# A change to a kernel

A Trainium2 kernel in Tile. Each change is traced through the code before it is run; then its result is given, and at the end why.

## The inputs

From the reference program:

~~~python
kernel_name = 'mk_gnn_ffn_d4_gnn_r32_202eb6'
~~~

The reference program's inputs, by name, type and shape:

~~~text
x: float32 [3125, 256]
src: int32 [50000]
dst: int32 [50000]
L0_gnn_W: float32 [256, 256]
L0_gnn_att_src: float32 [4, 64]
L0_gnn_att_dst: float32 [4, 64]
L0_gnn_bias: float32 [256]
L0_ffn_router_w: float32 [8, 256]
L0_ffn_w1: float32 [8, 256, 256]
L0_ffn_b1: float32 [8, 256]
L0_ffn_w2: float32 [8, 256, 256]
L0_ffn_b2: float32 [8, 256]
L1_gnn_W1: float32 [256, 256]
L1_gnn_a1_src: float32 [4, 64]
L1_gnn_a1_dst: float32 [4, 64]
L1_gnn_W2: float32 [256, 256]
L1_gnn_a2_src: float32 [1, 256]
L1_gnn_a2_dst: float32 [1, 256]
L1_ffn_U_i: float32 [256, 256]
L1_ffn_V_i: float32 [256, 256]
L1_ffn_b_i: float32 [256]
L1_ffn_U_f: float32 [256, 256]
L1_ffn_V_f: float32 [256, 256]
L1_ffn_b_f: float32 [256]
L1_ffn_U_c: float32 [256, 256]
L1_ffn_V_c: float32 [256, 256]
L1_ffn_b_c: float32 [256]
L1_ffn_U_o: float32 [256, 256]
L1_ffn_V_o: float32 [256, 256]
L1_ffn_b_o: float32 [256]
L2_gnn_W1: float32 [256, 256]
L2_gnn_b1: float32 [256]
L2_gnn_W2: float32 [256, 256]
L2_gnn_b2: float32 [256]
L2_gnn_W3: float32 [256, 256]
L2_gnn_b3: float32 [256]
L2_ffn_Wr: float32 [256, 8]
L2_ffn_br: float32 [8]
L2_ffn_ln_g: float32 [8, 256]
L2_ffn_ln_b: float32 [8, 256]
L2_ffn_W1: float32 [8, 256, 1024]
L2_ffn_b1: float32 [8, 1024]
L2_ffn_W2: float32 [8, 1024, 256]
L2_ffn_b2: float32 [8, 256]
L3_gnn_W: float32 [256, 256]
L3_ffn_Wg: float32 [256, 8]
L3_ffn_bg: float32 [8]
L3_ffn_W1: float32 [8, 256, 512]
L3_ffn_b1: float32 [8, 512]
L3_ffn_W2: float32 [8, 512, 256]
L3_ffn_b2: float32 [8, 256]
~~~

## The kernel

This version passes the check below. Parts that the changes do not touch are left out, as marked.

~~~python
from contextlib import ExitStack
import concourse.bass as bass
import concourse.tile as tile
from concourse import mybir
from concourse.ap import dram_disjoint_views
from concourse._compat import with_exitstack
from concourse.masks import make_identity
F32 = mybir.dt.float32
I32 = mybir.dt.int32
BF16 = mybir.dt.bfloat16
FP16 = mybir.dt.float16
AF = mybir.ActivationFunctionType
ALU = mybir.AluOpType
AX = mybir.AxisListType
PSUM = bass.MemoryType.PSUM
DRAM = bass.MemoryType.DRAM
P = 128
N = 3125
NT = 25
NP = NT * P
LAST = N - (NT - 1) * P
D = 256
KD = D // P
NH, HC = 4, 64
E = 8
EP, ET = 125, 400
DUMP = NP * NP
# ... lines 28 to 35 stand in the diff
ROUNDS = 5
SKIP = 20
TOL = 2.0**-16
EPS = 1e-5
NEG = -1.0e30
# ... lines 41 to 47 left out
class Net:
    def __init__(self, ctx, tc, w, out):
        self.tc, self.nc, self.w, self.out = tc, tc.nc, w, out
        nc = tc.nc
        const = ctx.enter_context(tc.tile_pool(name="const", bufs=1))
        dram = ctx.enter_context(tc.tile_pool(name="dram", bufs=1, space=DRAM))
# ... lines 54 to 56 left out
        self.ones = const.tile([P, P], F32, name="ones")
        nc.vector.memset(self.ones, 1.0)
        self.expo = const.tile([P, NT], F32, name="expo")
        nc.vector.memset(self.expo, -0.5)
        self.deg = const.tile([P, NT], F32, name="deg")
        self.real = const.tile([P, NT], F32, name="real")
# ... lines 63 to 69 stand in the diff
            out=self.after, in_=self.ones, compare_op=ALU.is_gt, fill=0.0, base=0,
            pattern=[[1, P]], channel_multiplier=-1,
        )
        self.ct = dram.tile([DUMP + P, 1], F32, name="ct")
        self.slot_views = dram_disjoint_views(self.slots, 8)
        self.result_views = dram_disjoint_views(self.results, 4)
        self.ctm = self.ct[0:DUMP, :].rearrange("(t p d) o -> p t (d o)", p=P, d=NP)
    def pool(self, ctx, name, bufs, **kw):
        if "space" not in kw:
            kw["reuse_waits"] = "tile"
        return ctx.enter_context(self.tc.tile_pool(name=name, bufs=bufs, **kw))
# ... lines 81 to 87 left out
    def load_row(self, pool, name, cols):
        t = pool.tile([P, cols], F32, name=name)
        self.nc.sync.dma_start(t, self.w[name].to_broadcast([P, cols]))
        return t
    def load_x(self):
# ... lines 93 to 95 left out
        for t0 in range(0, NT - 1, 6):
            rows = xin[t0 * P : (t0 + 6) * P, :]
            nc.sync.dma_start(self.x[:, t0 : t0 + 6, :], rows.rearrange("(t p) d -> p t d", p=P))
        nc.sync.dma_start(self.x[:LAST, NT - 1, :], xin[full:N, :])
    def store_x(self, t0, n):
        nc = self.nc
        whole = min(n, NT - 1 - t0)
        if whole > 0:
            rows = self.out[t0 * P : (t0 + whole) * P, :]
            nc.sync.dma_start(
                rows.rearrange("(t p) d -> p t d", p=P), self.x[:, t0 : t0 + whole, :]
# ... lines 107 to 123 stand in the diff
        def make(t0):
            mv = pool.tile([P, few, 2], F32, name=f"mv{t0}")
            rstd = pool.tile([P, few], F32, name=f"rstd{t0}")
            for j in range(few):
                st = pool.tile([P, 6], F32, name="bnst")
# ... lines 129 to 135 stand in the diff
                make(len(made) * few)
            mv, rstd = made[t // few]
            return mv[:, t % few, 0:1], rstd[:, t % few : t % few + 1]
        return of
    def normed(self, dst, src, stats, t):
        mean, rstd = stats(t)
        self.nc.vector.tensor_scalar(
            dst, src[:, t, :], mean, rstd, op0=ALU.subtract, op1=ALU.mult
        )
    def transposed(self, psum, dst, src):
# ... lines 146 to 150 left out
        return made.ins
    def in_line(self, turn, use, ahead=2):
        for t in range(NT + ahead):
            if t < NT:
                ins = turn(t)
            if t >= ahead:
                with self.tc.issue_after(ins):
                    use(t - ahead)
    def product(self, ps, xt, wt):
        for k in range(KD):
            self.nc.tensor.matmul(ps, xt[:, k, :], wt[:, k, :], start=(k == 0), stop=(k == KD - 1))
# ... lines 162 to 177 stand in the diff
            t = c.tile(shape, F32, name=name)
            nc.gpsimd.iota(
                t, pattern=pattern, base=0, channel_multiplier=channel,
                allow_small_or_imprecise_dtypes=True,
            )
            if to is None:
                return t
            short = to.tile(shape, FP16, name=name + "s")
            nc.vector.tensor_copy(short, t)
            return short
        starts = number("starts", [[WIN, 2 * HALF]])
# ... lines 189 to 197 stand in the diff
        below = c.tile(three, F32, name="below")
        nc.vector.tensor_tensor(
            below, pickf.unsqueeze(1).to_broadcast(three),
            starts[:EP, :].unsqueeze(2).to_broadcast(three), op=ALU.is_lt,
        )
        some = c.tile([EP, 2 * HALF], F32, name="some")
        nc.vector.tensor_reduce(some, below, AX.X, ALU.add)
        row = c.tile([HALF, 2], I32, name="row")
        first = c.tile([HALF, 2], F32, name="first")
        ps = psum.tile([P, 512], F32, name="tabp")
        for i in range(2):
            nc.tensor.matmul(
                ps[:HALF, i : i + 1], some[:, i * HALF : (i + 1) * HALF], self.ones[:EP, 0:1],
                start=True, stop=True,
            )
        nc.vector.tensor_scalar(
            first, ps[:HALF, :2], float(PICK), float(-PICK), op0=ALU.mult, op1=ALU.add
        )
# ... lines 216 to 229 stand in the diff
        low = c.tile(sides, F32, name="low")
        nc.vector.tensor_scalar(part, raw[:, :, :, 0], P - 1, None, op0=ALU.bitwise_and)
        nc.vector.tensor_copy(low, part)
        high = c.tile(sides, F32, name="high")
        nc.vector.tensor_scalar(part, raw[:, :, :, 0], 7, None, op0=ALU.logical_shift_right)
        nc.vector.tensor_copy(high, part)
        rel = c.tile(sides, F32, name="rel")
        nc.vector.tensor_copy(rel, raw[:, :, :, 1])
        for i in range(2):
            nc.vector.tensor_scalar(
                rel[:, i], rel[:, i], base[:, i : i + 1], None, op0=ALU.subtract
# ... lines 241 to 243 left out
        nc.vector.scalar_tensor_tensor(
            inside, rel, float(WIN), inside, op0=ALU.is_lt, op1=ALU.mult
        )
        key = c.tile(sides, F32, name="key")
        nc.vector.scalar_tensor_tensor(key, high, float(WIN), rel, op0=ALU.mult, op1=ALU.add)
        for t in (key, rel):
            nc.vector.scalar_tensor_tensor(t, t, 1.0, inside, op0=ALU.add, op1=ALU.mult)
# ... lines 251 to 257 stand in the diff
                    nc.tensor.transpose(
                        pt[:, j * HALF : (j + 1) * HALF], of[:, i, j * P : (j + 1) * P],
                        self.ident[:HALF, :HALF],
                    )
                nc.scalar.copy(
                    to[:, i * HALF : (i + 1) * HALF, :],
# ... lines 264 to 300 stand in the diff
            pr = psum.tile([P, 512], F32, name="tp")
            for j in range(n):
                nc.tensor.transpose(
                    pr[:, j * P : (j + 1) * P],
# ... lines 305 to 313 stand in the diff
            out = self.pool(ctx, "tabout", 2)
            keys = NT * WIN
            few, two = 8, 2
            block = 3 * P // WIN
            for w0 in range(0, 2 * HALF, block):
                n = min(block, 2 * HALF - w0)
                cols = out.tile([P, NT, block * WIN], F32, name="cols")
                for w in range(w0, w0 + n):
                    if w % few == 0:
                        four = [P, few // two, P, two * TILES]
                        lo = lows.tile(four, BF16, name="lo")
                        of = self.lowt[:, w : w + few, :]
                        nc.vector.tensor_tensor(
                            lo, of.rearrange("p (q two) j -> p q (two j)", two=two).unsqueeze(2)
                            .to_broadcast(four),
                            self.keys6.unsqueeze(1).to_broadcast(four), op=ALU.is_equal,
                        )
                    if w % two == 0:
                        four = [P, two, keys, TILES]
                        hi = hot.tile(four, BF16, name="hi")
                        nc.vector.tensor_tensor(
                            hi, self.keyt[:, w : w + two, :].unsqueeze(2).to_broadcast(four),
                            self.keys3.unsqueeze(1).to_broadcast(four), op=ALU.is_equal,
                        )
                    pa = acc.tile([P, 512], F32, name="pa")
                    for j in range(TILES):
                        nc.tensor.matmul(
                            pa[:, :keys], lo[:, w % few // two, :, w % two * TILES + j],
                            hi[:, w % two, :, j],
                            start=(j == 0), stop=(j == TILES - 1),
                        )
                    nc.scalar.copy(
# ... lines 346 to 351 stand in the diff
    def table_again(self):
        again = self.nc.values_load(self.left[0:1, 0:1], min_val=0, max_val=EP * ET)
        with self.tc.If(again > 0):
            self.zero_table()
            self.build_table()
    def zero_table(self):
        nc = self.nc
        with ExitStack() as ctx:
            z = self.pool(ctx, "zero", 1).tile([P, NP], F32, name="z")
# ... lines 361 to 364 left out
    def build_table(self):
        nc = self.nc
        with ExitStack() as ctx:
            c = self.pool(ctx, "edges", 1)
            wk = self.pool(ctx, "edgework", 3)
            psum = self.pool(ctx, "edgepsum", 4, space=PSUM)
            si = c.tile([EP, ET], I32, name="si")
            di = c.tile([EP, ET], I32, name="di")
            nc.sync.dma_start(si, self.w["src"].rearrange("(p t) -> p t", t=ET))
            nc.sync.dma_start(di, self.w["dst"].rearrange("(p t) -> p t", t=ET))
            before = c.tile([P, P], F32, name="before")
            nc.gpsimd.affine_select(
                out=before, in_=self.ones, compare_op=ALU.is_gt, fill=0.0, base=0,
                pattern=[[-1, P]], channel_multiplier=1,
            )
            dump = c.tile([P, 1], F32, name="dump")
            nc.gpsimd.iota(
                dump, pattern=[[0, 1]], base=DUMP, channel_multiplier=1,
# ... lines 383 to 395 left out
            for t0 in range(0, ET, 4):
                four = slice(t0, t0 + 4)
# ... lines 398 to 410 left out
                if (t0 + 4) % block == 0:
                    b = slice(t0 + 4 - block, t0 + 4)
                    first = wk.tile([EP, block], F32, name="first")
# ... lines 414 to 418 left out
            for t in range(ET):
                nc.gpsimd.indirect_dma_start(
                    out=self.ct,
                    out_offset=bass.IndirectOffsetOnAxis(ap=idx[:, t : t + 1], axis=0),
                    in_=cnt[:, t : t + 1],
                    in_offset=None,
                    compute_op=ALU.add,
                )
    def degrees(self, ctx, c, wk, di):
        nc = self.nc
        psum = self.pool(ctx, "degpsum", 1, space=PSUM)
        iota = c.tile([P, P], F32, name="iota")
        nc.gpsimd.iota(
            iota, pattern=[[1, P]], base=0, channel_multiplier=0,
# ... lines 433 to 443 left out
        pd = psum.tile([P, 512], F32, name="pd")
        eight = 8
        for t0 in range(0, ET, eight):
            hot = []
            for part, size in zip(parts, (NT, P)):
                three = [EP, eight, size]
                to = wk.tile(three, BF16, name=f"hot{size}")
# ... lines 451 to 475 left out
    def attention_weights(self, pool, name, att, nh):
# ... lines 477 to 479 left out
        for i, a in enumerate(att):
            row = self.load_row(pool, a, D)
# ... lines 482 to 495 left out
    def prepare(self, pool, psum, name, nh, hv):
# ... lines 497 to 507 left out
        pm = psum.tile([P, 512], F32, name="tp")
# ... lines 509 to 522 left out
        for t0, n in spans(5):
# ... lines 524 to 529 left out
    def sweep(self, ctx, name, nh, psum, source, target, begin, step, finish):
# ... lines 531 to 548 left out
        for i, (t0, n) in enumerate(chunks):
# ... lines 550 to 552 left out
            for s in range(NT):
                v = []
                for h in range(nh):
                    if h % two == 0:
                        pair = vpool.tile([P, two, wide * P], F32, name="v")
                    to = pair[:, h % two, :w]
# ... lines 559 to 574 left out
    def missed(self, pool, psum, name, den, need):
# ... lines 576 to 583 left out
        pc = psum.tile([P, 512], F32, name="tp")
        nc.tensor.matmul(pc[:1, :1], count, self.ones[:, 0:1], start=True, stop=True)
        return pc[:1, :1]
    def attend4(self, ctx, name, psum, hv, loops, need, done, ready=None):
        nc = self.nc
        nh = NH
        one = self.pool(ctx, name + "one", 1)
# ... lines 591 to 601 left out
        def step(acc, s, v):
            first, last, w = s == 0, s == NT - 1, v[0].shape[-1]
# ... lines 604 to 615 left out
        def finish(t0, n, acc):
            raw = one.tile([P, 3, 512], F32, name="raw")
# ... lines 618 to 620 left out
            def sums():
                pd = psum.tile([P, 4, P], F32, name="tp")
                for j in range(n):
                    nc.tensor.transpose(pd[:, j, :], raw[:, 2, j * P : (j + 1) * P], self.ident)
                den = dens[:, t0 : t0 + n, :]
                if loops:
                    nc.vector.tensor_add(den, pd[:, :n, ::32], owns[:, t0 : t0 + n, :])
                else:
                    nc.vector.tensor_copy(den, pd[:, :n, ::32])
                nc.vector.tensor_scalar(inv[:, :n, :], den, 1e-37, None, op0=ALU.max)
                nc.vector.reciprocal(inv[:, :n, :], inv[:, :n, :])
            def rows(j):
# ... lines 633 to 648 left out
            pieces = [sums]
# ... lines 650 to 659 left out
    def attend1(self, ctx, name, psum, hv, need, done):
        nc = self.nc
        one = self.pool(ctx, name + "one", 1)
# ... lines 663 to 686 left out
    def gnn0(self, experts):
        nc, x = self.nc, self.x
        with ExitStack() as ctx:
# ... lines 690 to 693 left out
            bad = c.tile([1, 1], I32, name="g0bad")
            with ExitStack() as inner:
                early = inner.enter_context(ExitStack())
                keep = self.pool(inner, "tab", 1)
                pc = self.pool(early, "g0proj", 1)
                self.load_x()
                wt = self.attention_weights(
                    pc, "L0_gnn_W", [f"L0_gnn_att_{side}" for side in ("src", "dst")], NH
                )
                work = self.pool(early, "tabwork", 1)
# ... lines 704 to 710 stand in the diff
                    xn = pw.tile([P, D], F32, name="xn")
                    self.normed(xn, x, stats, t)
                    xts[t] = pw.tile([P, KD, P], F32, name="xt")
                    xts["normed"] = nc.vector.scalar_tensor_tensor(
                        x[:, t, :], x[:, t, :], -1.0, xn, op0=ALU.add, op1=ALU.add
# ... lines 716 to 725 stand in the diff
            def done(t, num, inv):
                rows = wk.tile([P, NH, HC], F32, name="rows")
                for h in range(NH):
                    nc.scalar.mul(rows[:, h, :], num[:, h, :], inv[:, h : h + 1])
                r = rows.rearrange("p h c -> p (h c)")
# ... lines 731 to 738 left out
            with ExitStack() as inner:
                psum = self.pool(inner, "g0aps", 2, space=PSUM)
                missed = self.attend4(inner, "g0a", psum, hv, True, self.real, done, experts.front)
                nc.vector.tensor_copy(bad, missed)
                experts.plan(self.pool(inner, "g0plan", 1))
            again = nc.values_load(bad[0:1, 0:1], min_val=0, max_val=P * NT * NH)
        with self.tc.If(again > 0):
            self.load_x()
            self.gnn0_general()
            with ExitStack() as ctx:
                psum = self.pool(ctx, "g0againps", 2, space=PSUM)
                experts.begin(ctx)
                for t0, n in spans(4):
                    for piece in experts.front(psum, t0, n):
                        piece()
                experts.plan(self.pool(ctx, "g0plan2", 1))
    def gnn1(self):
# ... lines 756 to 758 left out
        with ExitStack() as ctx:
# ... lines 760 to 768 left out
            with ExitStack() as first:
# ... lines 770 to 772 left out
                with ExitStack() as inner, self.tc.using_default_side("right"):
                    pc = self.pool(inner, "g1proj", 1)
# ... lines 775 to 780 left out
                    xts = {}
                    def turn(t):
                        xn = pw.tile([P, D], F32, name="xn")
                        self.normed(xn, x, stats, t)
                        xts[t] = pw.tile([P, KD, P], F32, name="xt")
# ... lines 786 to 788 left out
                def between(t, num, inv):
                    rows = wk.tile([P, NH, HC], F32, name="rows")
# ... lines 791 to 821 left out
        for a, to in ((att[0], a_src), (att[1], a_dst)):
# ... lines 823 to 829 left out
    def attend(self, ctx, name, nh, loops, hv, scores, done):
# ... lines 831 to 835 left out
        one = self.pool(ctx, name + "one", 1)
        two = self.pool(ctx, name + "two", 2)
        accp = self.pool(ctx, name + "acc", 1, space=PSUM)
        psum = self.pool(ctx, name + "ps", 3, space=PSUM)
        for t0, n in spans(wide):
# ... lines 841 to 904 left out
            raw = one.tile([HC + 1, NH, cw], F32, name="raw")
            for h in range(NH):
                nc.scalar.copy(raw[:, h, :w], acc[h][: HC + 1, :w])
            for j in range(n):
# ... lines 909 to 917 left out
                rows = two.tile([P, NH, HC], F32, name="rows")
# ... lines 919 to 927 left out
    def gnn0_general(self):
        nc, x = self.nc, self.x
        with ExitStack() as ctx:
# ... lines 931 to 934 left out
            with ExitStack() as inner:
                pc = self.pool(inner, "gen_g0proj", 1)
# ... lines 937 to 958 left out
    def gnn1_general(self):
        nc, x = self.nc, self.x
        with ExitStack() as ctx:
# ... lines 962 to 966 left out
            with ExitStack() as first:
                c1 = self.pool(first, "gen_g1const1", 1)
                hv1, scores1 = self.layer_tiles(c1, "gen_g1a", NH)
                with ExitStack() as inner:
                    pc = self.pool(inner, "gen_g1proj", 1)
# ... lines 972 to 998 left out
        for t0, n in spans(wide):
# ... lines 1000 to 1017 left out
        for t0, n in spans(wide):
# ... lines 1019 to 1032 left out
    def gcn(self, name, weights, biases, loops, experts):
        nc, x = self.nc, self.x
        with ExitStack() as ctx:
# ... lines 1036 to 1053 left out
            else:
                experts.open_weights(0)
                experts.open_weights(1)
                some = c.tile([P, NT], F32, name="some")
# ... lines 1058 to 1063 left out
            xts = {}
            def turn(t):
                xn = wk.tile([P, D], F32, name="xn")
                self.normed(xn, x, stats, t)
                xts[t] = wk.tile([P, KD, P], F32, name="xt")
# ... lines 1069 to 1078 left out
            for i in range(len(weights) - 1):
                after = (other, last)[i].tile([P, NT, D], F32, name="hs")
# ... lines 1081 to 1105 left out
    def recurrence(self):
        nc, x = self.nc, self.x
        Q, R, NG = 4, 32, 3
        J = D // Q
        W = NG * J
        G, L = GROUPS, CHUNK
        T = G * R * L
        with ExitStack() as ctx:
# ... lines 1114 to 1117 left out
            for q in range(Q):
                row = self.w["lstm_b"][:, q].rearrange("o g j -> o (g j)")
# ... lines 1120 to 1130 left out
            ends = c.tile([P, 2, G, J], F32, name="ends")
# ... lines 1132 to 1160 left out
            with ExitStack() as inner:
# ... lines 1162 to 1173 left out
                def round_(begin=0):
                    first = wk.tile([P, 2, J], F32, name="first")
# ... lines 1176 to 1187 left out
                    def carried(g):
                        to = wk.tile([P, J], F32, name=f"hc{g}")
# ... lines 1190 to 1195 left out
                    for s in range(begin, L):
                        for g in range(G):
# ... lines 1198 to 1215 left out
                            made = nc.vector.scalar_tensor_tensor(
# ... lines 1217 to 1248 left out
                nc.vector.tensor_reduce(count, moved, AX.XYZ, ALU.add)
                pc = pst.tile([P, 512], F32, name="pc")
                nc.tensor.matmul(pc[:1, :1], count, self.ones[:, 0:1], start=True, stop=True)
                nc.vector.tensor_copy(bad, pc[:1, :1])
            moved_any = nc.values_load(bad[0:1, 0:1], min_val=0, max_val=2 * G * J * P)
            with self.tc.If(moved_any > 0):
                with ExitStack() as inner:
                    wk = self.pool(inner, "lwork2", 3)
                    psum = [self.pool(inner, f"lps2{g}", 2, space=PSUM) for g in range(G)]
                    with self.tc.For_i(0, G * R - ROUNDS + 1, 1):
                        round_()
            with ExitStack() as inner:
                hall = self.pool(inner, "lall", 1).tile([P, KD, NP], F32, name="hall")
                nc.gpsimd.memset(hall[:, :, T:], 0.0)
                for k in range(KD):
                    nc.vector.tensor_scalar(
                        hall[:, k, :T].rearrange("p (b g s) -> p g s b", g=G, s=L),
                        hist[:, :, :, k, :], 0.5, None, op0=ALU.mult,
                    )
                psum = self.pool(inner, "loutps", 4, space=PSUM)
# ... lines 1269 to 1274 left out
                    xs = x[:, t, :].rearrange("p (q k r) -> p k q r", k=KD, r=R)
                    nc.vector.tensor_add(
                        xs, xs, po[:, :D].rearrange("p (k q r) -> p k q r", k=KD, r=R)
                    )
class Experts:
    def __init__(self, net, ctx, name, hid, router, w1, b1, w2, b2, bias=None, gain=None,
                 shift=None, keep_tokens=False, weighted=True, store=False,
                 few=2):
        self.net, self.nc, self.tc, self.name, self.hid = net, net.nc, net.tc, name, hid
        self.names = (w1, w2)
        self.own, self.keep, self.weighted, self.store = gain is not None, keep_tokens, weighted, store
        nc = self.nc
        self.ctx, self.few, self.mats = ctx, few, [None, None]
        c = self.c = net.pool(ctx, name + "const", 1)
        self.router = net.load_matrix(c, router, E)
        self.bias = net.load_row(c, bias, E) if bias else None
        self.b2 = net.load(c, b2, [E, D])
        self.params = net.w[name + "_params"]
        three = [P, NT, E]
        self.logits = c.tile(three, F32, name="logits")
        self.sel = c.tile(three, F32, name="sel")
        self.pos = c.tile(three, F32, name="pos")
        self.slotf = c.tile([P, NT, 2], F32, name="slotf")
        self.sloti = c.tile([P, NT, 2], I32, name="sloti")
# ... lines 1299 to 1305 stand in the diff
        nc.gpsimd.iota(
            self.place, pattern=[[0, 1]], base=0, channel_multiplier=1,
            allow_small_or_imprecise_dtypes=True,
        )
        self.rows_to = c.tile([P, NT, 2], F32, name="rowsto")
        nc.gpsimd.iota(
            self.rows_to, pattern=[[2 * P, NT], [1, 2]], base=0, channel_multiplier=2,
            allow_small_or_imprecise_dtypes=True,
        )
        self.share = c.tile([P, NT, 2], F32, name="share")
# ... lines 1316 to 1321 stand in the diff
            nc.vector.memset(self.earlier[:, e, 0:e], 1.0)
    def begin(self, ctx):
        self.wk = self.net.pool(ctx, self.name + "front", 2)
        self.big = self.net.pool(ctx, self.name + "frontrows", 4 // self.few)
        self.nc.vector.tensor_copy(self.upto, self.first)
    def open_weights(self, which):
        nc, size = self.nc, 2 * self.hid
        with self.tc.using_default_side("right"):
            pool = self.net.pool(self.ctx, self.name + f"w{which}", 1)
            t = self.mats[which] = pool.tile([P, E * size], F32, name="w")
# ... lines 1332 to 1338 left out
    def normalized(self, src, dsts):
        nc, n = self.nc, len(src)
        mv = self.wk.tile([P, self.few, 2], F32, name="mv")
# ... lines 1342 to 1345 left out
        rstd = self.wk.tile([P, self.few], F32, name="rstd")
        nc.vector.tensor_scalar(rstd[:, :n], mv[:, :n, 1], EPS, None, op0=ALU.add)
        nc.gpsimd.tensor_tensor(rstd[:, :n], rstd[:, :n], self.net.expo[:, :n], op=ALU.pow)
        for j, x in enumerate(src):
            nc.vector.tensor_scalar(
                dsts[j], x, mv[:, j, 0:1], rstd[:, j : j + 1], op0=ALU.subtract, op1=ALU.mult
            )
    def front(self, psum, t0, n):
        nc, net, wk, x = self.nc, self.net, self.wk, self.net.x
        few = self.few
# ... lines 1356 to 1358 left out
        def norm():
            rows = got["rows"] = self.big.tile([P, few, 2, D + 1], F32, name="rows")
            to = [rows[:, j, 0, :D] for j in range(n)]
# ... lines 1362 to 1375 left out
        def route():
# ... lines 1377 to 1380 left out
            three, four = [P, n, E], [P, n, E, E]
# ... lines 1382 to 1388 left out
            tied = self.big.tile([P, few, E, E], F32, name="tied")[:, :n]
            ahead = self.big.tile([P, few, E, E], F32, name="ahead")[:, :n]
            nc.vector.tensor_tensor(tied, other, mine, op=ALU.is_equal)
            nc.vector.tensor_mul(tied, tied, self.earlier.unsqueeze(1).to_broadcast(four))
            nc.vector.tensor_tensor(ahead, other, mine, op=ALU.is_gt)
            nc.vector.tensor_add(ahead, ahead, tied)
            nc.vector.tensor_reduce(sel, ahead, AX.X, ALU.add)
            nc.vector.tensor_scalar(sel, sel, 2.0, None, op0=ALU.is_lt)
            if t0 + n == NT:
                nc.vector.tensor_mul(sel, sel, net.real[:, ts].unsqueeze(2).to_broadcast(three))
        def place():
# ... lines 1400 to 1403 left out
            nc.tensor.matmul(pr[:, :w], net.after, flat, start=True, stop=True)
            nc.tensor.matmul(pr[:, w : 2 * w], net.ones, flat, start=True, stop=True)
            for j in range(n):
                nc.vector.tensor_add(pos[:, j, :], pr[:, j * E : (j + 1) * E], self.upto)
                nc.vector.tensor_add(
                    self.upto, self.upto, pr[:, w + j * E : w + (j + 1) * E]
                )
            far = float(2**17)
            slots = self.slotf[:, ts, :]
            q = wk.tile([P, few, E], F32, name="q")[:, :n]
            nc.vector.scalar_tensor_tensor(q, pos, -far, sel, op0=ALU.add, op1=ALU.mult)
            nc.vector.tensor_reduce(slots[:, :, 0], q, AX.X, ALU.min)
            nc.vector.tensor_scalar(slots[:, :, 0], slots[:, :, 0], far, None, op0=ALU.add)
            q = wk.tile([P, few, E], F32, name="q")[:, :n]
            nc.vector.tensor_mul(q, pos, sel)
# ... lines 1419 to 1424 stand in the diff
            for r in range(2):
                nc.gpsimd.indirect_dma_start(
                    out=net.slot_views[(2 * t + r) % len(net.slot_views)],
                    out_offset=bass.IndirectOffsetOnAxis(ap=self.sloti[:m, t, r : r + 1], axis=0),
# ... lines 1429 to 1434 stand in the diff
        count = pool.tile([P, E], F32, name="count")
        nc.vector.tensor_sub(count, self.upto, self.first)
        whole = pool.tile([P, E], I32, name="whole")
        nc.vector.tensor_scalar(whole, count, float(P - 1), None, op0=ALU.add)
# ... lines 1439 to 1446 left out
        number = pool.tile([P, SLOTS], F32, name="number")
        nc.gpsimd.iota(
            number, pattern=[[1, SLOTS]], base=0, channel_multiplier=0,
            allow_small_or_imprecise_dtypes=True,
        )
        experts = pool.tile([P, E], F32, name="experts")
        nc.gpsimd.iota(
            experts, pattern=[[1, E]], base=0, channel_multiplier=0,
# ... lines 1455 to 1457 left out
        nc.vector.tensor_tensor(
            past, number.unsqueeze(2).to_broadcast(three),
            last.unsqueeze(1).to_broadcast(three), op=ALU.is_ge,
        )
        expert = pool.tile([P, SLOTS], F32, name="expert")
        nc.vector.tensor_reduce(expert, past, AX.X, ALU.add)
        nc.vector.tensor_mul(past, past, tiles.unsqueeze(1).to_broadcast(three))
        start = pool.tile([P, SLOTS], F32, name="start")
        nc.vector.tensor_reduce(start, past, AX.X, ALU.add)
        nc.vector.tensor_tensor(
            past, expert.unsqueeze(2).to_broadcast(three),
            experts.unsqueeze(1).to_broadcast(three), op=ALU.is_equal,
        )
        nc.vector.tensor_mul(past, past, count.unsqueeze(1).to_broadcast(three))
        left = pool.tile([P, SLOTS], F32, name="left")
        nc.vector.tensor_reduce(left, past, AX.X, ALU.add)
        nc.vector.tensor_sub(start, number, start)
        nc.vector.scalar_tensor_tensor(
            left, start, float(-P), left, op0=ALU.mult, op1=ALU.add
        )
        nc.vector.tensor_scalar(self.valid, left, self.place, None, op0=ALU.is_gt)
        nc.gpsimd.iota(
            self.result_rows, pattern=[[P, SLOTS]], base=2 * NP, channel_multiplier=1,
            allow_small_or_imprecise_dtypes=True,
        )
        regs = self.regs
        nc.vector.scalar_tensor_tensor(
            start, expert, float(E), start, op0=ALU.is_lt, op1=ALU.mult
        )
        nc.vector.tensor_scalar(expert, expert, float(E - 1), None, op0=ALU.min)
        nc.vector.tensor_copy(regs[:, :, 0], expert[0:1, :])
        nc.vector.tensor_scalar(
            regs[:, :, 1], expert[0:1, :], float(2 * self.hid), None, op0=ALU.mult
# ... lines 1491 to 1500 stand in the diff
        three = [P, NT, E]
        comb = self.sel
        if self.weighted:
            col = pool.tile([P, NT], F32, name="col")
            nc.vector.tensor_reduce(col, self.logits, AX.X, ALU.max)
            pr = pool.tile(three, F32, name="pr")
            nc.vector.tensor_sub(pr, self.logits, col.unsqueeze(2).to_broadcast(three))
            nc.scalar.activation(pr, pr, AF.Exp)
            nc.vector.tensor_mul(comb, comb, pr)
            nc.vector.tensor_reduce(col, comb, AX.X, ALU.add)
            nc.vector.tensor_scalar(col, col, 1e-37, None, op0=ALU.max)
            nc.vector.reciprocal(col, col)
            nc.vector.tensor_mul(comb, comb, col.unsqueeze(2).to_broadcast(three))
        share = self.share
        for r in range(2):
            mine = pool.tile(three, F32, name="mine")
            nc.vector.tensor_tensor(
                mine, self.pos, self.slotf[:, :, r : r + 1].to_broadcast(three), op=ALU.is_equal
            )
            nc.vector.tensor_mul(mine, mine, comb)
            nc.vector.tensor_reduce(share[:, :, r], mine, AX.X, ALU.add)
# ... lines 1522 to 1524 left out
    def run(self, planned=False):
        nc, net, tc, x = self.nc, self.net, self.tc, self.net.x
# ... lines 1527 to 1530 left out
        with ExitStack() as ctx:
            if self.mats[1] is None:
# ... lines 1533 to 1535 left out
            w1, w2 = self.mats
# ... lines 1537 to 1539 left out
            wk = net.pool(inner, self.name + "work", 2)
            psum = net.pool(inner, self.name + "ps", 2, space=PSUM)
            psh = net.pool(inner, self.name + "psh", 3, space=PSUM)
            pst = net.pool(inner, self.name + "pst", 2, space=PSUM)
            psy = net.pool(inner, self.name + "psy", 1, space=PSUM)
            state = {}
            def load(i):
                e = nc.values_load(
                    self.regs[0:1, i, 0:1], SP_ONLY, min_val=0, max_val=E - 1,
# ... lines 1549 to 1555 stand in the diff
                nc.sync.dma_start(rows, net.slots[bass.ds(at, P), :])
                par = xp.tile([P, pcols], F32, name="par")
                nc.sync.dma_start(
                    par, self.params[bass.ds(e, 1), :, :].rearrange("e p c -> (e p) c")
                )
                state[i] = {"rows": rows, "par": par}
            def turn(i):
# ... lines 1563 to 1565 left out
                for k in range(KD):
                    nc.tensor.transpose(
                        pt[:, k * P : (k + 1) * P], st["rows"][:, k * P : (k + 1) * P], net.ident
# ... lines 1569 to 1578 left out
                to = st["to"] = wk.tile([P, 1], I32, name="to")
                mine = self.result_rows[:, i : i + 1]
                nc.vector.copy_predicated(mine, self.valid[:, i : i + 1], st["rows"][:, D : D + 1])
                nc.vector.tensor_copy(to, mine)
            def expand(i):
                st = state[i]
                off = nc.values_load(
                    self.regs[0:1, i, 1:2], PE_ONLY, min_val=0, max_val=(E - 1) * 2 * hid,
                    skip_runtime_bounds_check_because="clamped on the chip",
# ... lines 1588 to 1613 left out
            def shrink(i):
                st = state.pop(i)
                py = psy.tile([P, 512], F32, name="py")
# ... lines 1617 to 1623 left out
                nc.gpsimd.indirect_dma_start(
                    out=net.result_views[i % len(net.result_views)],
                    out_offset=bass.IndirectOffsetOnAxis(ap=st["to"], axis=0),
# ... lines 1627 to 1644 left out
            for t0, n in spans(3):
                got = rp.tile([P, 3, 2, D], F32, name="got")
                full = min(n, NT - 1 - t0)
                if full:
                    nc.sync.dma_start(
                        got[:, :full],
                        net.results[2 * t0 * P : 2 * (t0 + full) * P, :].rearrange(
# ... lines 1652 to 1654 left out
                if t0 + n == NT:
                    nc.sync.dma_start(
                        got[:LAST, n - 1],
                        net.results[2 * (NT - 1) * P : 2 * N, :].rearrange(
# ... lines 1659 to 1661 left out
                for j in range(n):
                    t = t0 + j
                    m = P if t < NT - 1 else LAST
                    for r in range(2):
                        nc.vector.scalar_tensor_tensor(
                            x[:m, t, :], got[:m, j, r, :], share[:m, t, r : r + 1], x[:m, t, :],
                            op0=ALU.mult, op1=ALU.add,
                        )
                if self.store:
                    net.store_x(t0, n)
@with_exitstack
def gnn_ffn_kernel(ctx: ExitStack, tc: tile.TileContext, w, out: bass.AP):
    net = Net(ctx, tc, w, out)
    with ExitStack() as part:
        f0 = Experts(
            net, part, "f0", 256, "L0_ffn_router_w", "L0_ffn_w1", "L0_ffn_b1", "L0_ffn_w2",
            "L0_ffn_b2", keep_tokens=True, few=4,
        )
        net.gnn0(f0)
        f0.run(planned=True)
    net.gnn1()
    net.recurrence()
    with ExitStack() as part:
        f2 = Experts(
            net, part, "f2", 1024, "L2_ffn_Wr", "L2_ffn_W1", "L2_ffn_b1", "L2_ffn_W2", "L2_ffn_b2",
# ... lines 1687 to 1699 left out
def laid_out(inputs):
# ... lines 1701 to 1724 left out
    for part, to in (("U", "lstm_u"), ("V", "lstm_v"), ("b", "lstm_b")):
        gate = [a[f"L1_ffn_{part}_{g}"].reshape(-1, *quarters) for g in gates]
        a[to] = np.stack(gate, axis=2)
    edges = np.stack([a["src"], a["dst"]], axis=1)
# ... lines 1729 to 1748 left out
~~~

## The check

Each version is built for the chip and then run in the instruction-level simulator with its race detector on. The run must end, and the outputs must be finite and agree with the reference within bounds. A version can fail by a data race, a semaphore race, a deadlock, NaN or inf, wrong values, a read of memory that it has not written, or a refusal by the build. The simulator fills memory that was never written with NaN and refuses most reads of bytes that still belong to an earlier tile. Tile gives a tile its slot at its first write; tiles of one tag take their slots in the order in which the code first writes them, while other ready work may be reordered; a deadlock over slots is found when the kernel is built.

## Change 1, to the kernel above

~~~diff
--- before.py
+++ after.py
@@ -28,8 +28,10 @@
 GRP = 5
 WIN, HALF = 16, 100
 CAP, RUN, PICK = 384, 32, 25
-RUNS = EP * ET // RUN + 1
 TILES = CAP // P
+RUNS = EP * ET // RUN + 1 + (TILES - 1) * (P // RUN)
+TAIL = 5
+EACH = NP + TAIL * P
 SLOTS = (2 * N + E * (P - 1)) // P
 PE_ONLY, SP_ONLY = (mybir.EngineType.PE,), (mybir.EngineType.SP,)
 GROUPS, CHUNK = 2, 49
@@ -63,7 +65,7 @@
         nc.vector.memset(self.real, 1.0)
         nc.vector.tensor_reduce(self.real[:, NT - 1 :], self.ident[:, 0:LAST], AX.X, ALU.add)
         self.stash = dram.tile([P, NT * D], F32, name="stash")
-        self.slots = dram.tile([E * NP, D + 1], F32, name="slots")
+        self.slots = dram.tile([E * EACH, D + 1], F32, name="slots")
         self.results = dram.tile([2 * NP + SLOTS * P, D], F32, name="results")
         self.after = const.tile([P, P], F32, name="after")
         nc.gpsimd.affine_select(
@@ -107,17 +109,6 @@
             )
         if t0 + n == NT:
             nc.sync.dma_start(self.out[(NT - 1) * P : N, :], self.x[:LAST, NT - 1, :])
-    def clear_slots(self, pool):
-        nc = self.nc
-        z = pool.tile([P, D + 1], F32, name="z")
-        nc.vector.memset(z, 0.0)
-        nc.sync.dma_start(self.results[2 * NP : 2 * NP + P, :], z[:, :D])
-        many, pieces = E * NP // P, 8
-        rows = self.slots.rearrange("(p s r) d -> p s r d", p=P, s=pieces)
-        for s in range(pieces):
-            nc.sync.dma_start(
-                rows[:, s], z.unsqueeze(1).to_broadcast([P, many // pieces, D + 1])
-            )
     def norm_stats(self, pool, src):
         nc, few = self.nc, 5
         made = []
@@ -129,7 +120,9 @@
                 nc.vector.bn_stats(st, src[:, t0 + j, :])
                 nc.vector.bn_aggr(mv[:, j, :], st)
             nc.vector.tensor_scalar(rstd, mv[:, :, 1], EPS, None, op0=ALU.add)
-            nc.gpsimd.tensor_tensor(rstd, rstd, self.expo[:, :few], op=ALU.pow)
+            self.last_pow = nc.gpsimd.tensor_tensor(
+                rstd, rstd, self.expo[:, :few], op=ALU.pow
+            ).ins
             made.append((mv, rstd))
         def of(t):
             while len(made) * few < min(t + 3, NT):
@@ -162,16 +155,15 @@
     def edges_by_window(self, ctx, c, keep):
         nc = self.nc
         psum = self.pool(ctx, "tabps", 2, space=PSUM)
-        one = self.pool(ctx, "tabdeg", 1, space=PSUM)
         dram = self.pool(ctx, "tabdram", 1, space=DRAM)
         edges = self.w["edges"]
         picks = c.tile([EP, ET // PICK], I32, name="picks")
         nc.sync.dma_start(
             picks, self.w["dst"].rearrange("(p c s) -> p c s", c=ET // PICK, s=PICK)[:, :, 0]
         )
-        runs = dram.tile([RUNS, 2 * CAP], I32, name="runs")
+        runs = dram.tile([RUNS, 2 * P], I32, name="runs")
         nc.sync.dma_start(
-            runs, bass.AP(edges.tensor, edges.offset, [[2 * RUN, RUNS], [1, 2 * CAP]])
+            runs, bass.AP(edges.tensor, edges.offset, [[2 * RUN, RUNS], [1, 2 * P]])
         )
         def number(name, pattern, rows=P, to=None, channel=0):
             shape = [rows] + [size for step, size in pattern]
@@ -189,9 +181,9 @@
         base = number("base", [[WIN * HALF, 2]], HALF, channel=WIN)
         self.keys3 = number("keys3", [[1, NT * WIN], [0, TILES]], to=keep)
         self.keys6 = number("keys6", [[1, P], [0, 2 * TILES]], to=keep)
-        rows32 = number("rows32", [[1, 2 * WIN], [0, 2 * TILES]], to=c)
-        ones16 = c.tile([P, 1], BF16, name="ones16")
-        nc.vector.memset(ones16, 1.0)
+        self.rows32 = number("rows32", [[1, 2 * WIN], [0, 2 * TILES]], to=keep)
+        self.ones16 = keep.tile([P, 1], BF16, name="ones16")
+        nc.vector.memset(self.ones16, 1.0)
         pickf = c.tile([EP, ET // PICK], F32, name="pickf")
         nc.vector.tensor_copy(pickf, picks)
         three = [EP, 2 * HALF, ET // PICK]
@@ -216,14 +208,26 @@
         nc.vector.tensor_scalar(first, first, 0.0, None, op0=ALU.max)
         nc.vector.tensor_copy(row, first)
         nc.vector.tensor_scalar(row, row, RUN.bit_length() - 1, None, op0=ALU.logical_shift_right)
+        rows = c.tile([HALF, 2, TILES], I32, name="rows")
+        for j in range(TILES):
+            nc.vector.tensor_scalar(
+                rows[:, :, j], row, float(j * P // RUN), None, op0=ALU.add
+            )
+        return runs, rows, base, psum
+    def edges_by_column(self, c, keep, after, runs, rows, base, psum):
+        nc = self.nc
         raw = c.tile([HALF, 2, CAP, 2], I32, name="raw")
-        for i in range(2):
-            nc.gpsimd.indirect_dma_start(
-                out=raw[:, i].rearrange("p e c -> p (e c)"), out_offset=None, in_=runs,
-                in_offset=bass.IndirectOffsetOnAxis(ap=row[:, i : i + 1], axis=0),
-            )
-        return raw, base, rows32, ones16, psum, one
-    def edges_by_column(self, c, keep, raw, base, rows32, ones16, psum, one):
+        with self.tc.issue_after(self.last_pow):
+            for i in range(2):
+                for j in range(TILES):
+                    nc.gpsimd.indirect_dma_start(
+                        out=raw[:, i, j * P : (j + 1) * P].rearrange("p e c -> p (e c)"),
+                        out_offset=None, in_=runs,
+                        in_offset=bass.IndirectOffsetOnAxis(ap=rows[:, i, j : j + 1], axis=0),
+                    )
+        with self.tc.issue_after(after):
+            self.numbers_by_column(c, keep, raw, base, psum)
+    def numbers_by_column(self, c, keep, raw, base, psum):
         nc = self.nc
         sides = [HALF, 2, CAP]
         part = c.tile(sides, I32, name="part")
@@ -251,7 +255,7 @@
             nc.vector.tensor_scalar(t, t, -1.0, None, op0=ALU.add)
         turned = []
         for name, of in (("relt", rel), ("lowt", low), ("keyt", key)):
-            to = (keep if name != "relt" else c).tile([P, 2 * HALF, TILES], FP16, name=name)
+            to = keep.tile([P, 2 * HALF, TILES], FP16, name=name)
             for i in range(2):
                 pt = psum.tile([P, 512], F32, name="tabp")
                 for j in range(TILES):
@@ -264,37 +268,43 @@
                     pt[:, : TILES * HALF].rearrange("p (j w) -> p w j", w=HALF),
                 )
             turned.append(to)
-        relt, self.lowt, self.keyt = turned
+        self.relt, self.lowt, self.keyt = turned
+    def count_degrees(self, ctx, c):
+        nc = self.nc
+        relt = self.relt
+        one = self.pool(ctx, "tabdeg", 1, space=PSUM)
+        self.left = c.tile([1, 1], I32, name="left")
         odd = relt.rearrange("p (q two) j -> p q two j", two=2)[:, :, 1, :]
         out = c.tile([P, HALF, TILES], FP16, name="outside")
         nc.vector.tensor_scalar(out, odd, 0.0, float(WIN), op0=ALU.is_ge, op1=ALU.mult)
         nc.vector.tensor_add(odd, odd, out)
         pd = one.tile([P, 512], F32, name="pd")
-        quarter = HALF // 4
+        quarter = HALF // 10
         four = [P, quarter, 2 * WIN, 2 * TILES]
         pairs = relt.rearrange("p (q two) j -> p q (two j)", two=2)
-        for q0 in range(0, HALF, quarter):
+        def some(q0):
             hot = c.tile(four, BF16, name=f"same{q0 // quarter % 2}")
             nc.vector.tensor_tensor(
                 hot, pairs[:, q0 : q0 + quarter].unsqueeze(2).to_broadcast(four),
-                rows32.unsqueeze(1).to_broadcast(four), op=ALU.is_equal,
+                self.rows32.unsqueeze(1).to_broadcast(four), op=ALU.is_equal,
             )
             for q in range(q0, q0 + quarter):
                 t, r = divmod(q, 4)
                 for j in range(2 * TILES):
                     nc.tensor.matmul(
-                        pd[r * 32 : (r + 1) * 32, t : t + 1], hot[:, q - q0, :, j], ones16,
+                        pd[r * 32 : (r + 1) * 32, t : t + 1], hot[:, q - q0, :, j], self.ones16,
                         start=(j == 0), stop=(j == 2 * TILES - 1), tile_position=(0, r * 32),
                     )
-        nc.vector.tensor_scalar(self.deg, pd[:, :NT], 1.0, None, op0=ALU.add)
-        matched = c.tile([P, 1], F32, name="matched")
-        nc.vector.tensor_reduce(matched, pd[:, :NT], AX.X, ALU.add)
-        pm = psum.tile([P, 512], F32, name="tabp")
-        nc.tensor.matmul(pm[:1, :1], matched, self.ones[:, 0:1], start=True, stop=True)
-        self.left = keep.tile([1, 1], I32, name="left")
-        nc.vector.tensor_scalar(
-            self.left, pm[:1, :1], -1.0, float(EP * ET), op0=ALU.mult, op1=ALU.add
-        )
+        def sums():
+            nc.vector.tensor_scalar(self.deg, pd[:, :NT], 1.0, None, op0=ALU.add)
+            matched = c.tile([P, 1], F32, name="matched")
+            nc.vector.tensor_reduce(matched, pd[:, :NT], AX.X, ALU.add)
+            pm = one.tile([P, 512], F32, name="pm")
+            nc.tensor.matmul(pm[:1, :1], matched, self.ones[:, 0:1], start=True, stop=True)
+            nc.vector.tensor_scalar(
+                self.left, pm[:1, :1], -1.0, float(EP * ET), op0=ALU.mult, op1=ALU.add
+            )
+        return [lambda q0=q0: some(q0) for q0 in range(0, HALF, quarter)] + [sums]
     def on_all_partitions(self, to, col, psum):
         nc = self.nc
         for t0, n in spans(4):
@@ -305,9 +315,10 @@
                     col[:, t0 + j : t0 + j + 1].to_broadcast([P, P]), self.ident,
                 )
             nc.scalar.copy(to[:, t0 * P : (t0 + n) * P], pr[:, : n * P])
-    def table(self):
+    def table(self, keep):
         nc = self.nc
         with ExitStack() as ctx:
+            others = self.count_degrees(ctx, keep)
             acc = self.pool(ctx, "tabacc", 4, space=PSUM)
             lows = self.pool(ctx, "tablow", 2)
             hot = self.pool(ctx, "tabhot", 3)
@@ -346,6 +357,8 @@
                         cols[:, :, (w - w0) * WIN : (w - w0 + 1) * WIN],
                         pa[:, :keys].rearrange("p (t d) -> p t d", d=WIN),
                     )
+                    if others and w % 16 == 15:
+                        others.pop(0)()
                 nc.sync.dma_start(
                     self.ctm[:, :, w0 * WIN : (w0 + n) * WIN], cols[:, :, : n * WIN]
                 )
@@ -704,7 +717,7 @@
                 edges = self.edges_by_window(inner, work, keep)
                 pw = self.pool(early, "g0projwork", 4)
                 psum = self.pool(early, "g0projps", 4, space=PSUM)
-                self.clear_slots(pc)
+                nc.sync.dma_start(self.results[2 * NP : 2 * NP + P, :], experts.z[:, :D])
                 stats = self.norm_stats(pc, x)
                 xts = {}
                 def turn(t):
@@ -716,10 +729,9 @@
                     ).ins
                     return self.transposed(psum, xts[t], xn)
                 self.in_line(turn, lambda t: self.values(psum, xts[t], wt, hv, t))
-                with self.tc.issue_after(xts["normed"]):
-                    self.edges_by_column(work, keep, *edges)
+                self.edges_by_column(work, keep, xts["normed"], *edges)
                 early.close()
-                self.table()
+                self.table(keep)
             self.table_again()
             experts.begin(ctx)
             experts.open_weights(0)
@@ -1299,7 +1311,7 @@
         self.first = c.tile([P, E], F32, name="first")
         self.upto = c.tile([P, E], F32, name="upto")
         nc.gpsimd.iota(
-            self.first, pattern=[[NP, E]], base=0, channel_multiplier=0,
+            self.first, pattern=[[EACH, E]], base=0, channel_multiplier=0,
             allow_small_or_imprecise_dtypes=True,
         )
         self.place = c.tile([P, 1], F32, name="place")
@@ -1316,6 +1328,8 @@
         self.valid = c.tile([P, SLOTS], I32, name="valid")
         self.result_rows = c.tile([P, SLOTS], F32, name="resultrows")
         self.regs = c.tile([1, SLOTS, 4], I32, name="regs")
+        self.z = c.tile([P, D + 1], F32, name="z")
+        nc.vector.memset(self.z, 0.0)
         self.earlier = c.tile([P, E, E], F32, name="earlier")
         nc.vector.memset(self.earlier, 0.0)
         for e in range(1, E):
@@ -1419,6 +1433,19 @@
             nc.vector.tensor_reduce(slots[:, :, 1], q, AX.X, ALU.max)
             nc.vector.tensor_copy(self.sloti[:, ts, :], slots)
             nc.vector.tensor_copy(got["rows"][:, :n, :, D], self.rows_to[:, ts, :])
+        def clear():
+            ends = wk.tile([1, E], I32, name="ends")
+            tail = few + 1
+            nc.vector.tensor_copy(ends, self.upto[0:1, :])
+            for e in range(E):
+                at = nc.values_load(
+                    ends[0:1, e : e + 1], SP_ONLY, min_val=0, max_val=E * EACH - tail * P,
+                    skip_runtime_bounds_check_because="counted on the chip",
+                )
+                nc.sync.dma_start(
+                    net.slots[bass.ds(at, tail * P), :].rearrange("(p r) d -> p r d", p=P),
+                    self.z.unsqueeze(1).to_broadcast([P, tail, D + 1]),
+                )
         def send(j):
             t = t0 + j
             m = P if t < NT - 1 else LAST
@@ -1429,6 +1456,8 @@
                     in_=got["rows"][:m, j, r, :], in_offset=None,
                 )
         pieces = [norm] + [lambda j=j: turn(j) for j in range(n)] + [route, place]
+        if t0 + n < NT <= t0 + n + few:
+            pieces.append(clear)
         return pieces + [lambda j=j: send(j) for j in range(n)]
     def schedule(self, pool):
         nc = self.nc
@@ -1491,10 +1520,10 @@
         )
         nc.vector.tensor_scalar(start, start, float(P), None, op0=ALU.mult)
         nc.vector.scalar_tensor_tensor(
-            start, expert, float(NP), start, op0=ALU.mult, op1=ALU.add
+            start, expert, float(EACH), start, op0=ALU.mult, op1=ALU.add
         )
         nc.vector.tensor_scalar(
-            regs[:, :, 2], start[0:1, :], float(E * NP - P), None, op0=ALU.min
+            regs[:, :, 2], start[0:1, :], float(E * EACH - P), None, op0=ALU.min
         )
     def weights(self, pool):
         nc = self.nc
@@ -1549,7 +1578,7 @@
                     skip_runtime_bounds_check_because="clamped on the chip",
                 )
                 at = nc.values_load(
-                    self.regs[0:1, i, 2:3], SP_ONLY, min_val=0, max_val=E * NP - P,
+                    self.regs[0:1, i, 2:3], SP_ONLY, min_val=0, max_val=E * EACH - P,
                     skip_runtime_bounds_check_because="clamped on the chip",
                 )
                 rows = xp.tile([P, D + 1], F32, name="slots")
~~~

### Trace

1. Hunks in order.
- Constants: RUNS becomes 50000//32 + 1 + 2·4 = 1571; TAIL=5; EACH = 3200+640 = 3840.
- `slots` grows to 8·3840 rows. `clear_slots` goes.
- `norm_stats` keeps `self.last_pow`.
- `edges_by_window` drops pool `tabdeg`, narrows `runs` to 256 ints, puts `rows32` and `ones16` in `keep`, adds `rows` [100,2,3].
- `edges_by_column` makes six gathers of 128 edges, then calls `numbers_by_column`.
- `relt` moves to `keep`. `count_degrees` returns pieces (PSUM tags `pd`, `pm`; `keep` tags `same0`, `same1`, `outside`, `matched`, `left`).
- `table(keep)` runs a piece when `w % 16 == 15`.
- gnn0 zeroes one dump tile from `experts.z`.
- `first`, `start`, `regs` and the load bound use EACH. `Experts` gains `z`; `front` gains `clear`.

2. Do the gathers fetch the same edges? The old last row covered 1562·32+384 = 50368 edges; the new one covers 1570·32+128 = 50368. For window w the old row r held edges 32r..32r+383. Rows r, r+4, r+8 hold 32r..+127, +128..+255, +256..+383. `float(j * P // RUN)` gives 0, 4, 8. `first` is at most 25·2000−25 = 49975, so r ≤ 1561 and r+8 ≤ 1569 < 1571. The int32 add passes through fp32 and is exact below 2^24. The destination `raw[:, i, j * P : (j + 1) * P]` flattens to 256 ints, matching a row. All 384 columns of `raw` are written before `numbers_by_column` reads them.

3. Lifetimes and arguments. `return runs, rows, base, psum` meets `edges_by_column(work, keep, xts["normed"], *edges)` in the right positions. `work` closes at `early.close()`, after the gathers and the numbers. `tabdram` is on `inner` and stays open. `self.last_pow` exists because `in_line` has called `turn` for every t, and `make` stored the value. The order edge to the last pow points from a later instruction to one already traced; the pow needs only bn statistics of `x`, so no cycle forms.

4. Does every degree piece run? `quarter = HALF // 10` = 10, giving ten pieces plus `sums`, eleven. Trips w = 15, 31, …, 191 are twelve; the eleventh is w=175. First piece q=0..9 writes columns 0..2; a middle one q=50..59 columns 12..14; the last q=90..99 columns 22..24. Each column receives r=0..3, so `pd[:, :NT]` is fully written before `sums`. `some` builds `same0` and `same1` in turn with one slot each; the third piece's DVE write waits for the first piece's matmuls, which are earlier on PE. That wait ends.

5. PSUM flags. Each group of six matmuls in `pd` finishes before the next begins in that bank and quadrant. The Trainium skill's PSUM page says `first_mm` clears written bits over bank × quadrant without touching data, so finished columns survive. The interleaved `pa` groups lie in other banks. `pm` is its own tag.

6. PSUM space. In the projection: tabps 2 + g0projps 4 = 6, down from 7. In the table: tabps 2 (on `inner`) + `pd` 1 + `pm` 1 + tabacc 4 = 8 banks of 8. An outer PSUM pool opened in lines 690–693 would break this; those lines are left out and no printed line shows one.

7. Moved values. `self.left` is written in `sums` at w=175; `table_again` reads it later. It was in `keep` before also, so its pool lifetime is unaltered; its first write still precedes the read. `self.deg` is complete before `table` ends. `lowt` and `keyt` are unchanged.

8. SBUF. `keep` gains about relt 1200 + outside 600 + 2·3840 + rows32 384 bytes; `work` loses 2·9600 and those smaller tiles. The table pools total 2·38400 + 2·6144 + 3·4800 bytes, unaltered. `z` adds 1028 bytes for each `Experts`. The full sums include unseen tiles and cannot be formed.

9. Which rows of `slots` are read unwritten? With few=4 and `sweep`'s chunks, `clear` is added at t0=18, n=4: 22 < 25 <= 26. At t0=15, n=3: 18 < 25 <= 22 fails. `upto` then counts 22 tiles. It zeroes upto..upto+639 for each expert. The last chunk adds at most 309 rows and rounding up adds at most 127, under 640. Rows below `upto` were sent. With few=2, t0=22 qualifies, and tail 384 ≥ 256+127. Bound: 7·3840 + 3072 + 640 stays below 8·3840, so neighbouring experts are not hit.

10. Surplus slot tiles: `expert` reaches 8, `start` becomes 0, expert clamps to 7, address 7·3840. Those 128 rows are sent rows or cleared ones, since the cleared range begins where the sent rows end. No NaN is read there.

11. Is the clear ordered before the sends it overlaps? `place` updates `upto` before the `ends` copy, and the load of `ends` follows that copy. Sends of the same chunk go below `upto`. The final chunk's sends overlap the zeros, so an order is required; queue order would not give it, since the DMA page orders only by completion semaphore. The clear writes parent `net.slots`, and sends write `slot_views` of that parent. The views are declared disjoint from each other, not from the parent, so Tile must put a wait between parent write and view write. The load relies on the same relation in the other direction. The eight experts' clears touch disjoint ranges.

12. Operand forms. `(p r) d -> p r d` with 128·5 rows matches z broadcast to [128,5,257]; a repeating source is legal, and no destination element repeats. `ends` values stay under 30720, exact in fp32, and below `far` = 131072.

13. The dump row: `experts.z` is memset in `Experts.__init__`, before gnn0; `z[:, :D]` matches 256 columns. For the second user, old f0 rows are harmless since `clear` runs for each `front` sequence. Whether `sweep` consumes one extra piece lies in omitted lines.

14. No fault follows from the printed lines. The riskiest new access is the slot read past each count; `tail = few + 1` together with `if t0 + n < NT <= t0 + n + few` closes it. The remaining risk is space (8 banks, small SBUF growth) and the parent-view ordering. The forecast is that the version will pass.

Verdict before the run: it passes the check (chance of passing: 81 in 100).

### Result

The version passed the check.

## Why change 1 passed

A near version produced NaN or inf:

~~~text
NonfiniteError: slots_75 has 26471 nan elements, 80.46875%
~~~

From that version to this one:

~~~diff
--- before.py
+++ after.py
@@ -1292,10 +1292,10 @@
     def __init__(self, net, ctx, name, hid, router, w1, b1, w2, b2, bias=None, gain=None,
                  shift=None, keep_tokens=False, weighted=True, store=False,
-                 few=2, clears=False):
+                 few=2):
         self.net, self.nc, self.tc, self.name, self.hid = net, net.nc, net.tc, name, hid
         self.names = (w1, w2)
         self.own, self.keep, self.weighted, self.store = gain is not None, keep_tokens, weighted, store
         nc = self.nc
-        self.ctx, self.few, self.mats, self.clears = ctx, few, [None, None], clears
+        self.ctx, self.few, self.mats = ctx, few, [None, None]
         c = self.c = net.pool(ctx, name + "const", 1)
         self.router = net.load_matrix(c, router, E)
@@ -1329,7 +1329,6 @@
         self.result_rows = c.tile([P, SLOTS], F32, name="resultrows")
         self.regs = c.tile([1, SLOTS, 4], I32, name="regs")
-        if clears:
-            self.z = c.tile([P, D + 1], F32, name="z")
-            nc.vector.memset(self.z, 0.0)
+        self.z = c.tile([P, D + 1], F32, name="z")
+        nc.vector.memset(self.z, 0.0)
         self.earlier = c.tile([P, E, E], F32, name="earlier")
         nc.vector.memset(self.earlier, 0.0)
@@ -1437,13 +1436,14 @@
         def clear():
             ends = wk.tile([1, E], I32, name="ends")
+            tail = few + 1
             nc.vector.tensor_copy(ends, self.upto[0:1, :])
             for e in range(E):
                 at = nc.values_load(
-                    ends[0:1, e : e + 1], SP_ONLY, min_val=0, max_val=E * EACH - TAIL * P,
+                    ends[0:1, e : e + 1], SP_ONLY, min_val=0, max_val=E * EACH - tail * P,
                     skip_runtime_bounds_check_because="counted on the chip",
                 )
                 nc.sync.dma_start(
-                    net.slots[bass.ds(at, TAIL * P), :].rearrange("(p r) d -> p r d", p=P),
-                    self.z.unsqueeze(1).to_broadcast([P, TAIL, D + 1]),
+                    net.slots[bass.ds(at, tail * P), :].rearrange("(p r) d -> p r d", p=P),
+                    self.z.unsqueeze(1).to_broadcast([P, tail, D + 1]),
                 )
         def send(j):
@@ -1457,5 +1457,5 @@
                 )
         pieces = [norm] + [lambda j=j: turn(j) for j in range(n)] + [route, place]
-        if self.clears and t0 + n < NT <= t0 + n + few:
+        if t0 + n < NT <= t0 + n + few:
             pieces.append(clear)
         return pieces + [lambda j=j: send(j) for j in range(n)]
@@ -1705,5 +1705,5 @@
         f0 = Experts(
             net, part, "f0", 256, "L0_ffn_router_w", "L0_ffn_w1", "L0_ffn_b1", "L0_ffn_w2",
-            "L0_ffn_b2", keep_tokens=True, few=4, clears=True,
+            "L0_ffn_b2", keep_tokens=True, few=4,
         )
         net.gnn0(f0)
~~~

The place most likely to break is reading `slots` past an expert's count, since `clear_slots`, which zeroed all of it, is gone. `load` fetches whole 128-row tiles, so up to 127 rows past the last sent row must hold something. The rule comes from the checker: memory never written holds NaN.

`if t0 + n < NT <= t0 + n + few:` appends `clear` for every `Experts`. At that chunk the rows of `slots` from each expert's `upto` on are zeroed over `tail = few + 1` tiles. With `few=4` that is 640 rows, against 309 later rows plus 127 of rounding; with `few=2` it is 384 rows against 180.

The near version demanded `self.clears`, set only in the printed `f0` call. Later experts then relied on what `f0` left at its own ends. Where the last partial tile of a later expert reaches past the rows that `f0` sent and cleared there, it meets unwritten rows. The message fits: 26471 = 103 × 257, so 103 of 128 rows of one loaded `slots` tile were NaN and 25 were written. 80.46875% is 103/128. The message does not name the `Experts`, but the diff does not alter what `f0` clears: it had `clears=True`, and with `few=4` its `tail` equals `TAIL`, 5. The tile therefore belongs to a later `Experts`.

The trace in hindsight. Steps 9 and 13 decided it. Step 9 computed the cleared range for both values of `few`, and step 13 noted that "`clear` runs for each `front` sequence", which is exactly what the near version lacked.

Step 6 (outer PSUM pools) and step 13 (`sweep` taking the extra piece) rested on left-out lines. The pass settles both for the build and the simulator. Step 11's wait between the write to `net.slots` and the writes to `slot_views` was inferred from Tile; the run reported no race there, which says nothing of a chip.

To carry over. When a one-time clear of a shared DRAM buffer is replaced by clearing only past each count, check that every later user with its own counts clears its own ends, and compare the cleared rows with the rows still to come plus tile rounding.
